# A change to a kernel

A Trainium2 kernel in Tile for eight cores. Each change is traced through the code before it is run; then its result is given, and at the end why.

## The inputs

From the reference program:

~~~python
kernel_name = 'mk_xattn_ffn_d1_seqx_r4_8fc46e'
~~~

The reference program's inputs, by name, type and shape, before any split over the cores:

~~~text
x: bfloat16 [16, 256, 256]
ctx_1024: bfloat16 [16, 256, 256]
L0_xattn_Wq: bfloat16 [256, 256]
L0_xattn_bq: bfloat16 [256]
L0_xattn_Wk: bfloat16 [256, 256]
L0_xattn_bk: bfloat16 [256]
L0_xattn_Wv: bfloat16 [256, 256]
L0_xattn_bv: bfloat16 [256]
L0_xattn_Wo: bfloat16 [256, 256]
L0_xattn_bo: bfloat16 [256]
L0_ffn_router_w: bfloat16 [8, 256]
L0_ffn_router_b: bfloat16 [8]
L0_ffn_expert_w: bfloat16 [8, 256, 256]
L0_ffn_expert_b: bfloat16 [8, 256]
~~~

## The kernel

This version passes the check below.

~~~python
from contextlib import ExitStack
import numpy as np
import ml_dtypes
import concourse.bass as bass
import concourse.tile as tile
from concourse import mybir
from concourse.libnrt import PhysicalAddress
from concourse.replica_groups import get_dma_mask_from_physical, logical_to_physical_core_id
BF = mybir.dt.bfloat16
F32 = mybir.dt.float32
U32 = mybir.dt.uint32
A = mybir.AluOpType
F = mybir.ActivationFunctionType
X = mybir.AxisListType.X
ET = mybir.EngineType
def input_shard_spec():
    s = (("core_a", "core_b", "hbm"), None, None)
    return {"x": s, "ctx_1024": s, "L0_ffn_expert_w": s, "L0_ffn_expert_b": (s[0], None)}
def _tables():
    e = np.arange(128)
    swap = (e // 16) * 16 + (e % 16 + 8) % 16
    ident = np.eye(128, dtype=np.float32)
    perm = ident[:, swap]
    d = e % 16
    inv = 1.0 / 10000.0 ** (2.0 * (d % 8) / 16.0)
    ang = inv[:, None] * np.arange(256)[None, :]
    cos, sin = np.cos(ang), np.sin(ang) * np.where(d < 8, -1.0, 1.0)[:, None]
    par = (e // 16) % 2
    pm = np.stack([par == 0, par == 1], 1).astype(np.float32)
    c0 = np.concatenate([ident, perm], 1).astype(ml_dtypes.bfloat16)
    c1 = np.concatenate([cos, sin], 1).astype(ml_dtypes.bfloat16)
    iota = np.tile(np.arange(8, dtype=np.uint32).view(np.float32), (128, 1))
    hm = (np.arange(128)[:, None] // 16 == np.arange(8)[None, :]).astype(np.float32)
    c2 = np.concatenate([pm, iota, hm], 1)
    return c0, c1, c2
class Sched:
    LAT = {"T": 0.2, "V": 0.1, "S": 0.1, "P": 0.1, "X": 0.0}
    def __init__(self):
        self.ops, self.bank = {}, {}
        self.src = {}
        self.nfill = self.nmiss = 0
        self.avail = {}
    def source(self, name, t):
        self.src[name] = t
    def op(self, name, engs, dur, fn, deps, alloc=None, free=None, cls="G", late=False, bonus=0.0):
        alts = [(engs, dur)] if isinstance(engs, str) else engs
        assert name not in self.ops and name not in self.src, name
        self.ops[name] = dict(name=name, alts=alts, fn=fn, deps=deps, alloc=alloc, free=free, cls=cls, late=late, bonus=bonus, idx=len(self.ops))
    def run(self):
        ops, src = self.ops, self.src
        users = {}
        for o in ops.values():
            for d in o["deps"]:
                assert d in ops or d in src, (o["name"], d)
                users.setdefault(d, []).append(o["name"])
        cp = {}
        def path(n):
            if n not in cp:
                a = ops[n]["alts"][0]
                cp[n] = a[1] + self.LAT[a[0]] + max([path(m) for m in users.get(n, [])] + [ops[n]["bonus"]])
            return cp[n]
        for n in ops:
            path(n)
        end, eng_of = dict(src), {}
        free_at = {e: self.avail.get(e, 0.0) for e in "TVSPX"}
        bank_at = {f"{c}{i}": 0.0 for c, k in (("S", 2), ("G", 4)) for i in range(k)}
        held = set()
        todo, order = set(ops), []
        while todo:
            cand = []
            for n in todo:
                o = ops[n]
                if any(d not in end for d in o["deps"]):
                    continue
                best = None
                for e, dur in o["alts"]:
                    t = free_at[e] if e != "X" else 0.0
                    for d in o["deps"]:
                        lat = 0.0 if d in src else (0.06 if e == eng_of[d] == "T" else self.LAT[eng_of[d]] + (0.03 if e == eng_of[d] == "V" else 0.0))
                        t = max(t, end[d] + lat)
                    bk = None
                    if o["alloc"]:
                        fr = [(max(bank_at[k], t), bank_at[k], k) for k in bank_at if k[0] in o["cls"] and k not in held]
                        if not fr:
                            continue
                        t, _, bk = min(fr)
                    if best is None or t + dur < best[1] + best[2]:
                        best = (e, t, dur, bk)
                if best:
                    cand.append((best, n))
            assert cand, ("stuck", sorted(todo)[:10], held)
            tmin = min(c[0][1] for c in cand)
            best, n = max((c for c in cand if c[0][1] <= tmin + 0.12), key=lambda c: (not ops[c[1]]["late"], cp[c[1]], -ops[c[1]]["idx"]))
            e, t, dur, bk = best
            o = ops[n]
            todo.remove(n)
            if e == "T" and self.fill:
                g = free_at["T"]
                spare = [k for k in bank_at if k not in held and k != bk and bank_at[k] <= g]
                while t - g > 0.2 and spare:
                    order.append((g, len(order), None, spare[-1], None))
                    self.nfill += 1
                    g += 0.25
                self.nmiss += t - g > 0.2
            if e != "X":
                free_at[e] = t + dur
            end[n], eng_of[n] = t + dur, e
            if bk:
                held.add(bk)
                self.bank[o["alloc"]] = bk
            if o["free"]:
                k = self.bank[o["free"]]
                held.discard(k)
                bank_at[k] = t + dur + 0.1
            order.append((t, len(order), n, e, dict(self.bank)))
        self.bank_log = order
        full = dict(self.bank)
        self.bank.clear()
        self.bank.update(full)
        for t, _, n, e, _b in sorted(order, key=lambda r: (r[0], r[1])):
            if n is None:
                self.fill(e)
            else:
                ops[n]["fn"](e)
        self.length = max(end.values())
        print("PRED", self.length, self.nfill, self.nmiss)
def kernel(tc, ins, outs):
    nc = tc.nc
    V, S, P, T = nc.vector, nc.scalar, nc.gpsimd, nc.tensor
    c0, c1, c2 = (nc.inline_tensor(t, name=f"ktab{i}") for i, t in enumerate(_tables()))
    x, ctx, out = ins["x"], ins["ctx_1024"], outs[0]
    outv = out[:, :, :].rearrange("(r c) (q p) d -> c q p r d", c=2, p=128)
    with ExitStack() as es:
        cp = es.enter_context(tc.sbuf_pool(name="cst", bufs=1))
        wk = es.enter_context(tc.sbuf_pool(name="wk", bufs=3))
        sm = es.enter_context(tc.sbuf_pool(name="sm", bufs=3))
        pp = es.enter_context(tc.psum_pool(name="pp", bufs=1))
        def w2(name):
            return ins[name][:, :].rearrange("(g p) d -> p g d", p=128)
        def t2(ap):
            return ap.rearrange("(q p) d -> p q d", p=128)
        banks = {f"S{i}": pp.tile([128, 1024], F32, name=f"S{i}") for i in range(2)}
        banks.update({f"G{i}": pp.tile([128, 512], F32, name=f"G{i}") for i in range(4)})
        k0 = cp.tile([128, 2, 128], BF, name="k0")
        tab = cp.tile([128, 2, 256], BF, name="tab")
        kf = cp.tile([128, 18], F32, name="kf")
        xs = [cp.tile([128, 2, 256], BF, name=f"xs{b}") for b in range(2)]
        cs = [cp.tile([128, 2, 256], BF, name=f"cs{b}") for b in range(2)]
        wraw = {n: cp.tile([128, 2, 256], BF, name=f"w{n}") for n in "qkvo"}
        ball = cp.tile([128, 256], BF, name="ball")
        bal2 = cp.tile([128, 256], BF, name="bal2")
        ebc = cp.tile([128, 2], BF, name="ebc")
        rw = cp.tile([8, 256], BF, name="rw")
        ew = cp.tile([128, 2, 256], BF, name="ew")
        ewT = cp.tile([128, 2, 256], BF, name="ewT")
        EW = cp.tile([128, 8, 2, 256], BF, name="EW")
        recv = cp.tile([128, 4, 8, 256], BF, name="recv")
        mh = cp.tile([128, 2], F32, name="mh")
        wz = cp.tile([128, 512], BF, name="wz")
        vx = [cp.tile([128, 2, 16, 17], BF, name=f"vx{b}") for b in range(2)]
        ident, perm = k0[:, 0, :], k0[:, 1, :]
        BQ, BK = range(2)
        BV, BO, BR = range(3)
        def sel(r, n):
            return ident[:, r : r + 1].to_broadcast([128, n])
        pmask = kf[:, 0:2]
        iotau = kf[:, 2:10].bitcast(U32)
        hmask = kf[:, 10:18]
        es.enter_context(tc.manual_schedule())
        SP = nc.sync
        SP.dma_start(out=xs[0][:], in_=t2(x[0]))
        S.dma_start(out=k0[:], in_=c0[:, :].rearrange("p (a b) -> p a b", a=2))
        V.memset(wz[:], 0.0)
        SP.dma_start(out=cs[0][:], in_=t2(ctx[0]))
        P.dma_start(out=wraw["k"][:], in_=w2("L0_xattn_Wk"))
        V.memset(ball[:], 0.0)
        V.memset(bal2[:], 0.0)
        V.memset(mh[:], -0.5)
        SP.dma_start(out=wraw["q"][:], in_=w2("L0_xattn_Wq"))
        S.dma_start(out=ball[BK : BK + 1, :], in_=ins["L0_xattn_bk"][:].unsqueeze(0))
        P.dma_start(out=ball[BQ : BQ + 1, :], in_=ins["L0_xattn_bq"][:].unsqueeze(0))
        SP.dma_start(out=tab[:], in_=c1[:, :].rearrange("p (a b) -> p a b", a=2))
        SP.dma_start(out=kf[:], in_=c2[:, :])
        SP.dma_start(out=wraw["v"][:], in_=w2("L0_xattn_Wv"))
        SP.dma_start(out=bal2[BV : BV + 1, :], in_=ins["L0_xattn_bv"][:].unsqueeze(0))
        SP.dma_start(out=cs[1][:], in_=t2(ctx[1]))
        SP.dma_start(out=xs[1][:], in_=t2(x[1]))
        SP.dma_start(out=ew[:], in_=ins["L0_ffn_expert_w"][0].rearrange("(c p) d -> p c d", p=128))
        SP.dma_start(out=ebc[:], in_=ins["L0_ffn_expert_b"][0].rearrange("(c p) -> p c", p=128))
        SP.dma_start(out=bal2[BO : BO + 1, :], in_=ins["L0_xattn_bo"][:].unsqueeze(0))
        SP.dma_start(out=bal2[BR : BR + 1, 0:8], in_=ins["L0_ffn_router_b"][:].unsqueeze(0))
        SP.dma_start(out=rw[:], in_=ins["L0_ffn_router_w"][:, :])
        SP.dma_start(out=wraw["o"][:], in_=w2("L0_xattn_Wo"))
        cc = es.enter_context(tc.collective(replica_groups=[list(range(8))], shared_outs=[recv[:], EW[:]], sems=5))
        def cpy(eng, o, i):
            if eng == "V":
                V.tensor_copy(o, i)
            elif eng == "S":
                S.activation(o, i, F.Copy)
            else:
                P.tensor_copy(o, i)
        def arms(engines):
            for arm in tc.SwitchCoreId(engines, n=128):
                node = arm.pa.node_id
                rank = arm.logical % 8
                base = arm.logical - rank
                yield arm, node, rank, base, logical_to_physical_core_id(base, node)
        def send():
            for arm, node, rank, base, dst in arms([ET.Pool]):
                if not rank:
                    cc.wait_entry_barrier(synchronizes=[recv[:]])
                    continue
                to = PhysicalAddress.from_phys(dst, node_id=node)
                mask = get_dma_mask_from_physical(arm.pa.phys, dst)
                for u in range(4):
                    cc.remote_dma(recv[:, u, rank, :], ys[u], remote_sem=cc.sems[u], pid=to.pnc, routing_id=to.rid, dma_engine_mask=mask)
        def collect():
            for arm, node, rank, base, dst in arms([ET.Pool, ET.SP]):
                if rank:
                    continue
                total = 0
                for r in range(1, 8):
                    src = logical_to_physical_core_id(base + r, node)
                    total += bin(get_dma_mask_from_physical(src, dst)).count("1")
                cc.wait_entry_barrier(synchronizes=[recv[:]])
                for u in range(4):
                    if u == 3:
                        SP.dma_start(out=out[0:2, :, :].rearrange("c (q p) d -> p (c q) d", p=128), in_=yall[:])
                    cc.wait_inc(cc.sems[u], total, acquire=[recv[:, u]])
                    SP.dma_start(out=outv[u // 2, u % 2][:, 1:8, :], in_=recv[:, u, 1:8, :])
        sch = Sched()
        sch.fill = lambda k: T.matmul(banks[k][:, 0:512], lhsT=wz[:, 0:128], rhs=wz[:], start=True, stop=True)
        op = sch.op
        B = sch.bank
        def fb(name):
            return banks[B[name]][:, 0:512]
        def hb(name):
            return banks[B[name]][:, 0:512].bitcast(BF)
        def sb(name, shape=(128, 2, 256)):
            return cp.tile(list(shape), BF, name=name)
        wT = {n: sb(f"{n}T") for n in "qk"}
        bcol = cp.tile([128, 2, 2], F32, name="bcol")
        ctxT = [sb(f"cT{b}") for b in range(2)]
        xhT = [sb(f"xT{b}") for b in range(2)]
        xh = [sb(f"xh{b}") for b in range(2)]
        kr = [sb(f"kr{b}") for b in range(2)]
        qT = [sb(f"qr{b}") for b in range(2)]
        kz = [sb(f"kz{b}", (128, 2, 2, 256)) for b in range(2)]
        vT = sb("vT")
        stx = [cp.tile([128, 6], F32, name=f"st{u}") for u in range(4)]
        mvx = [cp.tile([128, 8], F32, name=f"mv{u}") for u in range(4)]
        yall = cp.tile([128, 4, 256], BF, name="yall")
        ys = [yall[:, u, :] for u in range(4)]
        VS512 = [("V", 0.33), ("S", 0.48)]
        VS256 = [("V", 0.20), ("S", 0.27)]
        for n, t in dict(x0=2.4, k0=2.9, c0=3.2, wk=3.6, bqk=3.7, wq=4.0, tab=4.4, kf=4.45, wv=5.05, bv=5.1, c1=5.85, x1=6.25, ew=6.65, bo=7.0, rw=7.4, wo=8.1).items():
            sch.source(n, t)
        def bias_cols():
            def pe(e):
                for dc in range(2):
                    T.transpose(hb("bcol")[:, dc * 128 : dc * 128 + 128], ball[:, dc * 128 : dc * 128 + 128], ident)
            op("bcol.t", "T", 0.13, pe, ["bqk", "k0"], alloc="bcol")
            op("bcol", "V", 0.08, lambda e: V.tensor_copy(bcol[:], hb("bcol")[:, 0:256].rearrange("p (c r) -> p c r", c=2)[:, :, 0:2]), ["bcol.t"], free="bcol")
        def tr4(name, src, dst, deps):
            def pe(e):
                tv = hb(name)[:, 0:512].rearrange("p (c k q) -> p c k q", c=2, k=2)
                for k in range(2):
                    for dc in range(2):
                        T.transpose(tv[:, dc, k, :], src[:, k, dc * 128 : dc * 128 + 128], ident)
            op(name + ".t", "T", 0.26, pe, deps + ["k0"], alloc=name)
            op(name, VS512, 0, lambda e: cpy(e, dst[:, :, 0:256], hb(name)[:, 0:512].rearrange("p (c q) -> p c q", c=2)), [name + ".t"], free=name)
        def xprep(b, eng):
            for q in range(2):
                u = 2 * b + q
                m = mvx[u]
                def stats(e, u=u, q=q):
                    V.bn_stats(stx[u][:], xs[b][:, q, :])
                def aggr(e, u=u, m=m):
                    V.bn_aggr(m[:, 0:2], stx[u][:])
                def rstd(e, m=m):
                    P.tensor_scalar(m[:, 2:3], m[:, 1:2], 1e-5, None, A.add)
                    P.tensor_tensor(m[:, 3:4], m[:, 2:3], mh[:, 0:1], A.pow)
                def norm(e, m=m, q=q):
                    if e == "V":
                        V.tensor_scalar(xh[b][:, q, :], xs[b][:, q, :], m[:, 0:1], m[:, 3:4], A.subtract, A.mult)
                    else:
                        P.tensor_scalar(xh[b][:, q, :], xs[b][:, q, :], m[:, 5:6], m[:, 3:4], A.add, A.mult)
                def neg(e, m=m):
                    P.tensor_scalar(m[:, 5:6], m[:, 0:1], -1.0, None, A.mult)
                op(f"bn{u}", "V", 0.34, stats, [f"x{b}"])
                op(f"ag{u}", "V", 0.08, aggr, [f"bn{u}"])
                op(f"rs{u}", "P", 0.8, rstd, [f"ag{u}"])
                if eng == "P":
                    op(f"ng{u}", "P", 0.18, neg, [f"ag{u}"])
                op(f"xh{u}", eng, 0.26 if eng == "V" else 0.53, norm, [f"rs{u}"] + ([f"ng{u}"] if eng == "P" else []))
                op(f"sd{u}", "P", 0.14, lambda e, m=m: P.tensor_tensor(m[:, 4:5], m[:, 2:3], m[:, 3:4], A.mult), [f"rs{u}"])
            tr4(f"xT{b}", xh[b], xhT[b], [f"xh{2 * b}", f"xh{2 * b + 1}"])
        def rope(name, cls, src, nblk, bsel, cosb, sinb, res, evac, add, mm, deps):
            w = 256 // nblk
            raw, tm1, tm2 = (cp.tile([128, nblk, w], BF, name=f"{name}{x}") for x in "rcs")
            view = lambda k: fb(name)[:, k * 256 : k * 256 + 256].rearrange("p (n w) -> p n w", n=nblk)
            op(name + ".p", "T", 0.12 * 2 * (1 if nblk == 1 else 1.1), lambda e: mm(view(0)), deps, alloc=name, cls=cls)
            def ev(e):
                for i in range(nblk):
                    bp = bcol[:, bsel[i][0], bsel[i][1] : bsel[i][1] + 1]
                    if e == "S":
                        S.activation(raw[:, i, :], view(0)[:, i, :], F.Identity, bias=bp)
                    else:
                        V.tensor_scalar(raw[:, i, :], view(0)[:, i, :], bp, None, A.add)
            op(name + ".e", evac, 0.3, ev, [name + ".p", "bcol"])
            op(name + ".r", "T", 0.13, lambda e: T.matmul(fb(name)[:, 256:512], lhsT=perm, rhs=raw[:].rearrange("p n w -> p (n w)"), start=True, stop=True), [name + ".e", "k0"])
            op(name + ".c", [("V", 0.2), ("P", 0.62)] if add == "VP" else [("P", 0.62)] if add == "P" else [("V", 0.2)], 0,
               lambda e: (V if e == "V" else P).tensor_tensor(tm1[:], raw[:], cosb, A.mult), [name + ".e", "tab"])
            op(name + ".s", "V", 0.34, lambda e: V.tensor_tensor(tm2[:], view(1), sinb, A.mult), [name + ".r", "tab"], free=name)
            op(name, [("V", 0.2), ("P", 0.62)] if add == "VP" else [("P", 0.62)] if add == "P" else [("V", 0.2)], 0,
               lambda e: (V if e == "V" else P).tensor_tensor(res, tm1[:], tm2[:], A.add), [name + ".c", name + ".s"])
        def k_all(b, g, evac, add, mask, cls="G"):
            name = f"K{b}{g}"
            def mm(ps):
                for dc in range(2):
                    T.matmul(ps[:, 0, :], lhsT=wT["k"][:, dc, g * 128 : g * 128 + 128], rhs=ctxT[b][:, dc, :], start=dc == 0, stop=dc == 1)
            rope(name, cls, None, 1, [(g, BK)], tab[:, 0:1, :], tab[:, 1:2, :], kr[b][:, g : g + 1, :], evac, add, mm, ["Wk", f"cT{b}"])
            def km(e, par):
                if e == "V":
                    V.tensor_scalar(kz[b][:, g, par, :], kr[b][:, g, :], pmask[:, par : par + 1], None, A.mult)
                else:
                    P.tensor_scalar(kz[b][:, g, par, :], kr[b][:, g, :], pmask[:, par : par + 1], 1.0, A.mult, A.mult)
            for par in range(2):
                op(f"kz{b}{g}{par}", mask, 0.2, lambda e, par=par: km(e, par), [name, "kf"])
        def q_all(u, evac, add, cls="G"):
            b, q = divmod(u, 2)
            sl = slice(q * 128, q * 128 + 128)
            def mm(ps):
                for g in range(2):
                    for dc in range(2):
                        T.matmul(ps[:, g, :], lhsT=wT["q"][:, dc, g * 128 : g * 128 + 128], rhs=xhT[b][:, dc, sl], start=dc == 0, stop=dc == 1)
            cosb, sinb = (tab[:, i : i + 1, sl].to_broadcast([128, 2, 128]) for i in range(2))
            rope(f"Q{u}", cls, None, 2, [(0, BQ), (1, BQ)], cosb, sinb, qT[b][:, :, sl], evac, add, mm, ["Wq", f"xT{b}"])
        def v_all(b):
            name = f"V{b}"
            def view():
                return fb(name).rearrange("p (k e) -> p k e", k=2)
            def pe(e):
                pv = view()
                for k in range(2):
                    for dc in range(2):
                        T.matmul(pv[:, k, :], lhsT=ctxT[b][:, dc, k * 128 : k * 128 + 128], rhs=vT[:, dc, :], start=dc == 0, stop=False)
                    T.matmul(pv[:, k, :], lhsT=sel(BV, 128), rhs=bal2[:], start=False, stop=True)
            op(name + ".p", "T", 0.75, pe, ["WvT", f"cT{b}", "bv"], alloc=name)
            op(name, [("V", 0.6), ("S", 0.48)], 0, lambda e: cpy(e, vx[b][:, :, :, 0:16], view().rearrange("p k (h d) -> p k h d", d=16)), [name + ".p"], free=name)
        rm = cp.tile([8, 2], F32, name="rm")
        rc = cp.tile([8, 256], BF, name="rc")
        rcT = cp.tile([128, 2, 8], BF, name="rcT")
        boT = cp.tile([128, 2], BF, name="boT")
        woX = cp.tile([128, 2, 264], BF, name="woX")
        cb = cp.tile([128, 16], F32, name="cb")
        t0 = cp.tile([128, 4, 8], F32, name="t0")
        def router():
            op("r0", "V", 0.34, lambda e: V.tensor_reduce(rm[:, 0:1], rw[:], X, A.add), ["rw"])
            op("r1", "V", 0.07, lambda e: V.tensor_scalar(rm[:, 1:2], rm[:, 0:1], 1.0 / 256.0, None, A.mult), ["r0"])
            op("r2", "V", 0.2, lambda e: V.tensor_scalar(rc[:], rw[:], rm[:, 1:2], None, A.subtract), ["r1"])
            def pe1(e):
                t = hb("RT")
                for dc in range(2):
                    T.transpose(t[:, 256 + dc * 8 : 264 + dc * 8], rc[:, dc * 128 : dc * 128 + 128], ident[0:8, 0:8])
                    T.transpose(t[:, dc * 128 : dc * 128 + 128], bal2[:, dc * 128 : dc * 128 + 128], ident)
            op("r3", "T", 0.4, pe1, ["r2", "bo", "bv", "k0"], alloc="RT")
            op("r4", "V", 0.08, lambda e: V.tensor_copy(rcT[:].rearrange("p c e -> p (c e)"), hb("RT")[:, 256:272]), ["r3"])
            op("r5", "V", 0.08, lambda e: V.tensor_copy(boT[:], hb("RT")[:, 0:256].rearrange("p (c e) -> p c e", c=2)[:, :, BO]), ["r3", "r4"], free="RT")
            def pe2(e):
                ps = fb("RP")
                for dc in range(2):
                    for oc in range(2):
                        T.matmul(ps[:, dc * 8 : dc * 8 + 8], lhsT=wraw["o"][:, oc, dc * 128 : dc * 128 + 128], rhs=rcT[:, oc, :], start=oc == 0, stop=oc == 1)
                for oc in range(2):
                    T.matmul(ps[:, 16:24], lhsT=boT[:, oc : oc + 1].to_broadcast([128, 128]), rhs=rcT[:, oc, :], start=oc == 0, stop=oc == 1)
                T.matmul(ps[:, 24:32], lhsT=sel(BR, 128), rhs=bal2[:, 0:8], start=True, stop=True)
                for u in range(4):
                    b, q = divmod(u, 2)
                    o = 32 + u * 8
                    for dc in range(2):
                        T.matmul(ps[:, o : o + 8], lhsT=xhT[b][:, dc, q * 128 : q * 128 + 128], rhs=rcT[:, dc, :], start=dc == 0, stop=dc == 1)
            op("r6", "T", 0.4, pe2, ["r5", "wo", "xT0", "xT1"], alloc="RP")
            op("r7", "V", 0.08, lambda e: V.tensor_copy(woX[:, :, 256:264], fb("RP")[:, 0:16].rearrange("p (c e) -> p c e", c=2)), ["r6"])
            op("r8", "V", 0.08, lambda e: V.tensor_copy(cb[:], fb("RP")[:, 16:32]), ["r6"])
            def tz(e):
                for u in range(4):
                    o = 32 + u * 8
                    V.scalar_tensor_tensor(t0[:, u, :], fb("RP")[:, o : o + 8], mvx[u][:, 4:5], cb[:, 0:8], A.mult, A.add)
            op("r9", "V", 0.6, tz, ["r7", "r8", "sd0", "sd1", "sd2", "sd3"], free="RP")
        recs = cp.tile([128, 64], F32, name="recs")
        def slow_unit(u):
            b, qc = divmod(u, 2)
            with tc.sbuf_pool(name=f"slow{u}", bufs=1) as sp:
                onz = sp.tile([128, 256], BF, name="onz")
                km = sp.tile([128, 2, 256], BF, name="km")
                pz = sp.tile([128, 2, 256], BF, name="pz")
                pzT = sp.tile([128, 2, 2, 128], BF, name="pzT")
                mz = sp.tile([128, 2, 4], F32, name="mz")
                with tc.For_i(0, 8, 1) as i:
                    for g in range(2):
                        sp_, tp_, op_ = banks["G0"][:, 0:256], banks["G1"][:, 0:128].bitcast(BF), banks["G2"][:, 0:16]
                        V.tensor_scalar(km[:, g, :], kr[b][:, g, :], hmask[:, bass.ds(i, 1)], None, A.mult)
                        T.matmul(sp_, lhsT=qT[b][:, g, qc * 128 : qc * 128 + 128], rhs=km[:, g, :], start=True, stop=True)
                        V.tensor_reduce(mz[:, g, 0:1], sp_, X, A.max)
                        V.tensor_scalar(mz[:, g, 1:2], mz[:, g, 0:1], -0.25, None, A.mult)
                        S.activation(pz[:, g, :], sp_, F.Exp, bias=mz[:, g, 1:2], scale=0.25, accum_out=mz[:, g, 2:3])
                        V.reciprocal(mz[:, g, 3:4], mz[:, g, 2:3])
                        for kc in range(2):
                            T.transpose(tp_[:, kc * 128 : kc * 128 + 128], pz[:, g, kc * 128 : kc * 128 + 128], ident)
                        V.tensor_copy(pzT[:, g].rearrange("p c q -> p (c q)"), tp_)
                        vxf = vx[b][:].rearrange("p k h d -> p k (h d)")
                        for kc in range(2):
                            T.matmul(op_, lhsT=pzT[:, g, kc, :], rhs=vxf[:, kc, bass.ds(i * 17 + g * 136, 16)], start=kc == 0, stop=kc == 1)
                        V.tensor_scalar(onz[:, bass.ds(i * 16 + g * 128, 16)], op_, mz[:, g, 3:4], None, A.mult)
                s2 = Sched()
                for n_, k_ in (("w", "G0"), ("c", "G1"), ("y", "G2")):
                    B[f"{n_}_z{u}"] = k_
                tail(u, False, (s2, sp, onz))
                for o in s2.ops.values():
                    o["fn"](o["alts"][0][0])
        pts = [cp.tile([128, 2, 2, 2, 128], BF, name=f"pt{i}") for i in range(4)]
        def step(n):
            u, s = divmod(n, 4)
            b, qc = divmod(u, 2)
            g, jp = divmod(s, 2)
            pt = pts[n % 4]
            def scv():
                return banks[B[f"sc{n}"]][:].rearrange("p (r a k q) -> p r a k q", r=2, a=2, k=2)
            def score(e):
                sc = scv()
                for par in range(2):
                    for kc in range(2):
                        for rt in range(2):
                            j = 2 * jp + rt
                            T.matmul(
                                sc[:, rt, par, kc, :],
                                lhsT=kz[b][32 * j : 32 * j + 32, g, par, kc * 128 : kc * 128 + 128],
                                rhs=qT[b][32 * j : 32 * j + 32, g, qc * 128 : qc * 128 + 128],
                                start=True, stop=True, tile_position=(32 * j, 0),
                            )
            def pv(e):
                o_ps = fb(f"o{u}")[:, 0:272].rearrange("p (h d) -> p h d", d=17)
                for rt in range(2):
                    for par in range(2):
                        h = 8 * g + 2 * (2 * jp + rt) + par
                        for kc in range(2):
                            T.matmul(o_ps[:, h, :], lhsT=pt[:, rt, par, kc, :], rhs=vx[b][:, kc, h, :], start=kc == 0, stop=kc == 1)
            op(f"sc{n}", "T", 0.38, score, [f"kz{b}{g}0", f"kz{b}{g}1", f"Q{u}"] + ([f"sc{n - 1}"] if n else []), alloc=f"sc{n}", cls="S")
            op(f"ex{n}", "S", 0.91, lambda e: S.activation(pt[:], scv(), F.Exp, scale=0.25), [f"sc{n}"] + ([f"pv{n - 4}"] if n >= 4 else []), free=f"sc{n}")
            op(f"pv{n}", "T", 0.30, pv, [f"ex{n}", f"V{b}"] + ([f"pv{n - 1}"] if n else []), alloc=f"o{u}" if s == 0 else None)
        def tail(u, last=False, slow=None):
            b, qc = divmod(u, 2)
            cls = "GS" if last else "G"
            pool, fx, op = (cp, "", sch.op) if slow is None else (slow[1], "z", slow[0].op)
            f = lambda name, w, dt=F32: pool.tile([128, w], dt, name=f"{name}{fx}{u if slow is None else ''}")
            rec = recs[:, 16 * u : 16 * u + 16]
            s6, mv, rs, lg = f("s6", 6), f("mw", 4), f("rz", 2), f("lg", 8)
            mx, ix, sw, oh, mr, ex = f("mx", 8), f("ix", 8, U32), f("sw", 6), f("oh", 8, U32), f("mr", 8), f("ex", 8)
            on, x2, xgf_, oTf, xTf = (f("on", 256, BF) if slow is None else slow[2]), f("x2", 256), f("xg", 1024, BF), f("oT", 256, BF), f("xgT", 1024, BF)
            xg, oT, xT = xgf_[:].rearrange("p (g d) -> p g d", g=4), oTf[:].rearrange("p (c q) -> p c q", c=2), xTf[:].rearrange("p (g c q) -> p g c q", g=4, c=2)
            N = lambda s: f"{s}_{fx}{u}"
            ov = lambda: fb(f"o{u}")[:, 0:272].rearrange("p (h d) -> p h d", d=17)
            pw = lambda: fb(N("w"))
            if slow is None:
                op(N("rec"), "V", 0.17, lambda e: V.reciprocal(rec, ov()[:, :, 16]), [f"pv{4 * u + 3}"])
                op(N("on"), "V", 0.34, lambda e: V.tensor_tensor(on[:].rearrange("p (h d) -> p h d", d=16), ov()[:, :, 0:16], rec.unsqueeze(2).to_broadcast([128, 16, 16]), A.mult), [N("rec")], free=f"o{u}")
            def t_o(e):
                for dc in range(2):
                    T.transpose(hb(N("w"))[:, 528 + dc * 128 : 656 + dc * 128], on[:, dc * 128 : dc * 128 + 128], ident)
            op(N("oTt"), "T", 0.15, t_o, [N("on")] if slow is None else [], alloc=N("w"), cls=cls)
            op(N("oT"), VS256, 0, lambda e: cpy(e, oTf[:], hb(N("w"))[:, 528:784]), [N("oTt")])
            def wo(e):
                ps = pw()
                T.matmul(ps[:, 0:256], lhsT=sel(BO, 128), rhs=bal2[:], start=True, stop=False)
                T.matmul(ps[:, 0:256], lhsT=ident, rhs=xs[b][:, qc, :], start=False, stop=False)
                for dc in range(2):
                    T.matmul(ps[:, 0:256], lhsT=oT[:, dc, :], rhs=woX[:, dc, 0:256], start=False, stop=dc == 1)
                for dc in range(2):
                    T.matmul(ps[:, 256:264], lhsT=oT[:, dc, :], rhs=woX[:, dc, 256:264], start=dc == 0, stop=dc == 1)
            op(N("wo"), "T", 0.55, wo, [N("oT")] + (["WoT", "r9"] if slow is None else []))
            op(N("bn"), "V", 0.34, lambda e: V.bn_stats(s6[:], pw()[:, 0:256]), [N("wo")])
            op(N("x2"), "S", 0.27, lambda e: S.activation(x2[:], pw()[:, 0:256], F.Copy), [N("wo"), N("bn")])
            op(N("ag"), "V", 0.08, lambda e: V.bn_aggr(mv[:, 0:2], s6[:]), [N("bn")])
            op(N("lg"), "V", 0.08, lambda e: V.tensor_tensor(lg[:], pw()[:, 256:264], t0[:, u, :], A.add), [N("wo"), N("bn"), N("x2")], free=N("w"))
            def rstd(e):
                P.tensor_scalar(rs[:, 1:2], mv[:, 1:2], 1e-5, None, A.add)
                P.tensor_tensor(rs[:, 0:1], rs[:, 1:2], mh[:, 0:1], A.pow)
            def shift(e):
                P.tensor_tensor(mv[:, 2:3], rs[:, 1:2], rs[:, 0:1], A.mult)
                P.tensor_tensor(mv[:, 3:4], mv[:, 2:3], mv[:, 0:1], A.subtract)
            op(N("rs"), "P", 0.8, rstd, [N("ag")])
            op(N("nm"), "P", 0.35, shift, [N("rs")])
            op(N("lz"), "V", 0.14, lambda e: V.scalar_tensor_tensor(lg[:], lg[:], rs[:, 0:1], cb[:, 8:16], A.mult, A.add), [N("lg"), N("rs")])
            op(N("mx"), "V", 0.33, lambda e: V.max_with_indices(mx[:], ix[:], lg[:]), [N("lz")])
            op(N("mk"), "V", 0.08, lambda e: V.scalar_tensor_tensor(oh[:, 0:4], ix[:, 0:1].to_broadcast([128, 4]), 3, iotau[:, 0:4], A.bitwise_and, A.bitwise_xor), [N("mx")])
            op(N("nx"), "V", 0.07, lambda e: V.tensor_scalar(sw[:, 0:1], mx[:, 0:1], -1.0, None, A.mult), [N("mx")])
            op(N("mr"), "V", 0.13, lambda e: V.tensor_scalar(mr[:, 0:4], oh[:, 0:4], 0.0, rs[:, 0:1], A.is_equal, A.mult), [N("mk")])
            op(N("mn"), "V", 0.13, lambda e: V.tensor_scalar(mr[:, 4:8], mr[:, 0:4], mv[:, 3:4], None, A.mult), [N("mr"), N("nm")])
            def xgf(e, g):
                o, i = xg[:, g, :], x2[:]
                if e == "V":
                    V.tensor_scalar(o, i, mv[:, 3:4], mr[:, g : g + 1], A.add, A.mult)
                elif e == "S":
                    S.activation(o, i, F.Identity, bias=mr[:, 4 + g : 5 + g], scale=mr[:, g : g + 1])
                else:
                    P.tensor_scalar(o, i, mv[:, 3:4], mr[:, g : g + 1], A.add, A.mult)
            for g in range(4):
                op(N(f"xg{g}"), [("P", 0.53), ("V", 0.33), ("S", 0.49)], 0, lambda e, g=g: xgf(e, g), [N("x2"), N("mr"), N("mn")])
            op(N("ex"), "S", 0.29, lambda e: S.activation(ex[:], lg[:], F.Exp, bias=sw[:, 0:1], accum_out=sw[:, 2:3]), [N("nx")])
            op(N("sr"), "V", 0.08, lambda e: V.reciprocal(sw[:, 3:4], sw[:, 2:3]), [N("ex")])
            op(N("a1"), "V", 0.07, lambda e: V.scalar_tensor_tensor(sw[:, 5:6], ix[:, 0:1], 4.0, sw[:, 3:4], A.is_ge, A.mult), [N("sr")])
            op(N("a0"), "V", 0.07, lambda e: V.tensor_tensor(sw[:, 4:5], sw[:, 3:4], sw[:, 5:6], A.subtract), [N("a1")])
            def xt(e, g):
                for dc in range(2):
                    i = (2 * g + dc) * 128
                    T.transpose(hb(N("c"))[:, i : i + 128], xg[:, g, dc * 128 : dc * 128 + 128], ident)
            for g in range(4):
                op(N(f"xt{g}"), "T", 0.13, lambda e, g=g: xt(e, g), [N(f"xg{g}")] + ([N("xt0")] if g else []), alloc=N("c") if g == 0 else None, cls=cls)
            xf = xTf[:]
            if last:
                for h in range(2):
                    op(N(f"xe{h}"), VS512, 0, lambda e, h=h: cpy(e, xf[:, 512 * h : 512 * h + 512], hb(N("c"))[:, 512 * h : 512 * h + 512]), [N(f"xt{g}") for g in range(4)] + ([N("xe0")] if h else []), free=N("c") if h else None)
                xe = [N("xe0"), N("xe0"), N("xe1"), N("xe1")]
            else:
                op(N("xe"), [("V", 0.6), ("S", 0.9)], 0, lambda e: cpy(e, xf, hb(N("c"))), [N(f"xt{g}") for g in range(4)], free=N("c"))
                xe = [N("xe")] * 4
            ew4 = EW[:].rearrange("p (j g) c o -> p g c j o", j=2)
            def ymm(e, g, j):
                for dc in range(2):
                    T.matmul(fb(N("y"))[:, j], lhsT=xT[:, g, dc, :], rhs=ew4[:, g, dc], start=g == 0 and dc == 0, stop=g == 3 and dc == 1)
            def ymj(e, g, j):
                for dc in range(2):
                    T.matmul(fb(N(f"y{j}_"))[:, 0:256], lhsT=xT[:, g, dc, :], rhs=ew4[:, g, dc, j, :], start=g == 0 and dc == 0, stop=g == 3 and dc == 1)
            xgs = [N(f"xg{g}") for g in range(4)]
            if last:
                for j in range(2):
                    for g in range(4):
                        d = N(f"y{j}_{g - 1}") if g else (N("y0_3") if j else N("a0"))
                        op(N(f"y{j}_{g}"), "T", 0.25, lambda e, g=g, j=j: ymj(e, g, j), [xe[g], d] + ([] if slow else ["EW"]), alloc=N(f"y{j}_") if g == 0 else None, cls=cls)
                y0, y1 = (lambda: fb(N("y0_"))[:, 0:256]), (lambda: fb(N("y1_"))[:, 0:256])
                d0, d1, f0, f1 = N("y0_3"), N("y1_3"), N("y0_"), N("y1_")
            else:
                for g in range(4):
                    op(N(f"y{g}"), "T", 0.5, lambda e, g=g: ymm(e, g, slice(0, 512)), [xe[g]] + ([] if slow else ["EW"]) + ([N(f"y{g - 1}")] if g else []), alloc=N("y") if g == 0 else None, cls=cls)
                y0, y1 = (lambda: fb(N("y"))[:, 0:256]), (lambda: fb(N("y"))[:, 256:512])
                d0, d1, f0, f1 = N("y3"), N("y3"), None, N("y")
            op(N("z0"), "V", 0.4, lambda e: V.scalar_tensor_tensor(x2[:], y0(), sw[:, 4:5], x2[:], A.mult, A.add), [d0, N("a0")] + xgs, free=f0)
            op(N("z1"), "V", 0.4, lambda e: V.scalar_tensor_tensor(ys[u], y1(), sw[:, 5:6], x2[:], A.mult, A.add), [N("z0"), d1], free=f1, bonus=4.0 * (3 - u))
        one = cp.tile([128, 128], BF, name="one")
        def ones(e):
            P.memset(one[:], 1.0)
            for b in range(2):
                P.memset(vx[b][:, :, :, 16:17], 1.0)
        sch.avail["P"] = 2.2
        sch.avail["S"] = 3.0
        sch.avail["V"] = 0.9
        sch.avail["T"] = 3.0
        op("ones", "P", 0.3, ones, [], late=True)
        EV = [("S", 0.3), ("V", 0.34)]
        EV2 = [("S", 0.42), ("V", 0.44)]
        tr4("cT0", cs[0], ctxT[0], ["c0"])
        tr4("Wk", wraw["k"], wT["k"], ["wk"])
        bias_cols()
        xprep(0, "V")
        tr4("Wq", wraw["q"], wT["q"], ["wq"])
        k_all(0, 0, EV, "V", [("V", 0.2), ("P", 0.45)], cls="S")
        q_all(0, EV2, "V", cls="S")
        k_all(0, 1, EV, "V", [("V", 0.2), ("P", 0.45)])
        tr4("WvT", wraw["v"], vT, ["wv"])
        v_all(0)
        q_all(1, EV2, "VP")
        ews = cp.tile([128, 2], F32, name="ews")
        ewc = cp.tile([128, 2], F32, name="ewc")
        ew2 = sb("ew2")
        op("es", "V", 0.6, lambda e: V.tensor_reduce(ews[:], ew[:], X, A.add), ["ew"])
        op("ed", "V", 0.07, lambda e: V.tensor_tensor(ewc[:], ebc[:], ews[:], A.subtract), ["es"])
        op("ec", "V", 0.07, lambda e: V.tensor_scalar(ewc[:], ewc[:], 1.0 / 256.0, None, A.mult), ["ed"])
        def ewadd(e, c):
            if e == "V":
                V.tensor_scalar(ew2[:, c, :], ew[:, c, :], ewc[:, c : c + 1], None, A.add)
            else:
                P.tensor_scalar(ew2[:, c, :], ew[:, c, :], ewc[:, c : c + 1], 1.0, A.add, A.mult)
        for c in range(2):
            op(f"ew2{c}", [("V", 0.2), ("P", 0.5)], 0, lambda e, c=c: ewadd(e, c), ["ec"])
        tr4("ewT", ew2, ewT, ["ew20", "ew21"])
        def bcast(e):
            cc.remote_dma_broadcast_einops(
                EW[:].rearrange("p r c o -> p r (c o)"), ewT[:].rearrange("p c o -> p (c o)"), remote_sem=cc.sems[4], repeat="R p f -> S p R f"
            )
        op("bc", "P", 0.3, bcast, ["ewT"])
        op("bcw", "X", 4.5, lambda e: None, ["bc"])
        op("EW", "T", 0.1, lambda e: cc.wait_inc(cc.sems[4], 16, acquire=[EW[:]]), ["bcw"])
        tr4("cT1", cs[1], ctxT[1], ["c1"])
        xprep(1, "P")
        for g in range(2):
            k_all(1, g, EV, "VP", [("V", 0.2), ("P", 0.45)])
        v_all(1)
        q_all(2, EV2, "VP")
        q_all(3, EV2, "VP")
        router()
        tr4("WoT", wraw["o"], woX, ["wo"])
        for n in range(16):
            step(n)
        for u in range(4):
            tail(u, u == 3)
        for _ in range(6):
            T.matmul(banks["G3"][:], lhsT=wz[:, 0:128], rhs=wz[:], start=True, stop=True)
        ck = cp.tile([128, 6], F32, name="ck")
        okb = cp.tile([128, 2], BF, name="okb")
        cnt = cp.tile([1, 2], mybir.dt.int32, name="cnt")
        HI = 1.0e20
        def check(b):
            r, d = recs[:, 32 * b : 32 * b + 32], [f"rec_{2 * b}", f"rec_{2 * b + 1}"]
            op(f"c0{b}", "V", 0.1, lambda e: V.tensor_reduce(ck[:, 3 * b : 3 * b + 1], r, X, A.max), d)
            op(f"c1{b}", "V", 0.1, lambda e: V.tensor_reduce(ck[:, 3 * b + 1 : 3 * b + 2], r, X, A.min), d)
            op(f"c2{b}", "V", 0.07, lambda e: V.tensor_scalar(ck[:, 3 * b + 2 : 3 * b + 3], ck[:, 3 * b : 3 * b + 1], HI, None, A.is_le), [f"c0{b}"])
            op(f"c3{b}", "V", 0.07, lambda e: V.scalar_tensor_tensor(okb[:, b : b + 1], ck[:, 3 * b + 1 : 3 * b + 2], 1.0 / HI, ck[:, 3 * b + 2 : 3 * b + 3], A.is_ge, A.mult), [f"c1{b}", f"c2{b}"])
            def pe(e):
                for i in range(b + 1):
                    T.matmul(fb(f"c{b}")[:, 0:1], lhsT=one[:], rhs=okb[:, i : i + 1], start=i == 0, stop=i == b)
            op(f"c4{b}", "T", 0.1, pe, [f"c3{b}", "ones"], alloc=f"c{b}", cls="GS")
            op(f"c5{b}", "V", 0.07, lambda e: V.tensor_copy(cnt[:, b : b + 1], fb(f"c{b}")[0:1, 0:1]), [f"c4{b}"], free=f"c{b}")
        for b in range(2):
            check(b)
        sch.run()
        every = nc.values_load(cnt[0:1, 1:2], min_val=0, max_val=256)
        with tc.If(every == 256):
            send()
        with tc.If(every != 256):
            for u in range(4):
                slow_unit(u)
            send()
        collect()
~~~

## The check

Each version is built for the chip and then run in the instruction-level simulator with its race detector on. The run must end, and the outputs must be finite and agree with the reference within bounds. A version can fail by a data race, a semaphore race, a deadlock, NaN or inf, wrong values, a read of memory that it has not written, or a refusal by the build. The simulator fills memory that was never written with NaN and refuses most reads of bytes that still belong to an earlier tile. Tile gives a tile its slot at its first write; tiles of one tag take their slots in the order in which the code first writes them, while other ready work may be reordered; a deadlock over slots is found when the kernel is built. The race detector takes semaphore waits and drains, with what follows from them, as order. Queue order serves between TensorE's matmuls and transposes, except in the row-tile case below; on another engine it does not order a compute instruction's write after an earlier compute instruction's read, whatever the distance. It also counts as data races, when nothing orders them, two engines on one PSUM bank and 32-partition quadrant, reads included; two matmuls from different row tiles of one tiling mode into one bank and quadrant; and two Pool instructions in which different Q7 cores both read or both write the same 16 partitions, the cores being counted from each operand's start partition. A wait on an engine's compute instruction covers its earlier compute instructions. Most reads of SBUF or PSUM bytes last written under another tensor's name are refused, padding included.

## Change 1, to the kernel above

~~~diff
--- before.py
+++ after.py
@@ -606,28 +606,22 @@
             tail(u, u == 3)
         for _ in range(6):
             T.matmul(banks["G3"][:], lhsT=wz[:, 0:128], rhs=wz[:], start=True, stop=True)
-        ck = cp.tile([128, 6], F32, name="ck")
-        okb = cp.tile([128, 2], BF, name="okb")
-        cnt = cp.tile([1, 2], mybir.dt.int32, name="cnt")
+        ck = cp.tile([128, 64], F32, name="ck")
+        okb = cp.tile([128, 64], BF, name="okb")
+        cnt = cp.tile([1, 65], F32, name="cnt")
         HI = 1.0e20
-        def check(b):
-            r, d = recs[:, 32 * b : 32 * b + 32], [f"rec_{2 * b}", f"rec_{2 * b + 1}"]
-            op(f"c0{b}", "V", 0.1, lambda e: V.tensor_reduce(ck[:, 3 * b : 3 * b + 1], r, X, A.max), d)
-            op(f"c1{b}", "V", 0.1, lambda e: V.tensor_reduce(ck[:, 3 * b + 1 : 3 * b + 2], r, X, A.min), d)
-            op(f"c2{b}", "V", 0.07, lambda e: V.tensor_scalar(ck[:, 3 * b + 2 : 3 * b + 3], ck[:, 3 * b : 3 * b + 1], HI, None, A.is_le), [f"c0{b}"])
-            op(f"c3{b}", "V", 0.07, lambda e: V.scalar_tensor_tensor(okb[:, b : b + 1], ck[:, 3 * b + 1 : 3 * b + 2], 1.0 / HI, ck[:, 3 * b + 2 : 3 * b + 3], A.is_ge, A.mult), [f"c1{b}", f"c2{b}"])
-            def pe(e):
-                for i in range(b + 1):
-                    T.matmul(fb(f"c{b}")[:, 0:1], lhsT=one[:], rhs=okb[:, i : i + 1], start=i == 0, stop=i == b)
-            op(f"c4{b}", "T", 0.1, pe, [f"c3{b}", "ones"], alloc=f"c{b}", cls="GS")
-            op(f"c5{b}", "V", 0.07, lambda e: V.tensor_copy(cnt[:, b : b + 1], fb(f"c{b}")[0:1, 0:1]), [f"c4{b}"], free=f"c{b}")
-        for b in range(2):
-            check(b)
+        GOOD = int(np.float32(128 * 64).view(np.int32))
+        def within(e):
+            P.tensor_scalar(ck[:], recs[:], HI, None, A.is_le)
+            P.scalar_tensor_tensor(okb[:], recs[:], 1.0 / HI, ck[:], A.is_ge, A.mult)
+        op("ck0", "P", 0.45, within, [f"rec_{u}" for u in range(4)], bonus=20.0)
+        op("ck1", "T", 0.1, lambda e: T.matmul(fb("ck")[:, 0:64], lhsT=one[:], rhs=okb[:], start=True, stop=True), ["ck0", "ones"], alloc="ck", cls="GS", bonus=20.0)
+        op("ck2", "S", 0.25, lambda e: S.activation(cnt[:, 0:64], fb("ck")[0:1, 0:64], F.Copy, accum_out=cnt[:, 64:65]), ["ck1"], free="ck", bonus=20.0)
         sch.run()
-        every = nc.values_load(cnt[0:1, 1:2], min_val=0, max_val=256)
-        with tc.If(every == 256):
+        every = nc.values_load(cnt[0:1, 64:65].bitcast(mybir.dt.int32), min_val=0, max_val=GOOD)
+        with tc.If(every == GOOD):
             send()
-        with tc.If(every != 256):
+        with tc.If(every != GOOD):
             for u in range(4):
                 slow_unit(u)
             send()
~~~

### Trace

1. The diff, hunk by hunk.
 - `ck` grows from [128, 6] to [128, 64] F32, `okb` from [128, 2] to [128, 64] BF, and `cnt` from [1, 2] int32 to [1, 65] F32.
 - `check(b)` with its ops `c0b`..`c5b` and bank names `c0`, `c1` goes.
 - `GOOD` is the bit pattern of float 8192.
 - `ck0` puts two Pool instructions on `recs`, `ck`, `okb`.
 - `ck1` is one matmul into a bank named `ck`, class "GS".
 - `ck2` is a ScalarE Copy from that bank with `accum_out=cnt[:, 64:65]`.
 - All three new ops carry `bonus=20.0`.
 - `values_load` reads `cnt[0:1, 64:65]` as int32, and both `tc.If` compare against `GOOD`.

2. Tiles. `ck`, `okb` and `cnt` come from `cp` with `bufs=1`, each with its own name and created once. Growth is well under 1 KiB per partition. `ck` and `okb` are written in full before they are read. `cnt[:, 0:64]` and `cnt[:, 64:65]` are both outputs of one activation. No unwritten byte is read there.

3. Who writes `recs`? `rec_u` does `V.reciprocal(rec, ov()[:, :, 16])` with `rec = recs[:, 16 * u : 16 * u + 16]`: columns 0-15, 16-31, 32-47 and 48-63. `ck0` depends on `rec_0`..`rec_3`, so all 64 columns are written in emission order before the Pool read. Tile derives the V to Pool wait from the tile accesses. `recs` has no later writer, because the slow `tail` skips the `rec` op. No race here.

4. Names and scheduler. `assert name not in self.ops and name not in self.src`: sources include `c0`, `c1`, `k0`, `kf`; the new names are `ck0`..`ck2`. None collide. Bank name `ck` is distinct from the `c_u` of `N("c")`, and the bank is freed by `ck2`, the last reader. The removed `c0`, `c1` banks have no other user.

5. Does `bonus=20.0` leave the list scheduler stuck? `path` adds the bonus to `ck2`, so `ck1`, `ck0`, every `rec_u` and everything upstream (`pv`, `ex`, `sc`, K, Q, V) gains up to about 20. Tails and the router rank lower.
 - The G banks held by tails are `o_u`, `w_u`, `c_u`, `y_u`.
 - `o_u` is freed by `on_u`, which needs only `rec_u`.
 - `w_u` needs `WoT` and `r9`, and `r9` needs bank RP once.
 - For RP to starve, w0, w1 and w2 would have to be held along with a fourth bank. The router's `r6`, which takes RP, waits for `wo`, which arrives at 8.1, and for `xT0` and `xT1`, while w2 needs twelve exponentials of 0.91.
 - A candidate starts whenever it lies within 0.12 of the earliest one, so the router fills idle time.
 - `xe` frees `c_u` and `z1` frees `y_u`.

 No cycle is visible, and emission follows start times that respect the dependencies.

6. PSUM. `ck1` writes `fb("ck")[:, 0:64]`, 256 bytes in one bank, with `start=True, stop=True` as a single matmul. `lhsT=one[:]` is [128, 128] and `rhs=okb[:]` is [128, 64], both bf16. `one` is written by "ones", which is in the dependency list. `ck2` reads partition 0, columns 0-63. The PSUM page of the Trainium skill forbids two engines on one bank and quadrant at once; Tile orders same-bank pairs of two engines within a tensor, and fill matmuls are placed on banks not held in the plan. This closes.

7. Arithmetic. Element: (rec >= 1e-20) * (rec <= 1e20) = 1 for an ordinary denominator. First, middle and last columns each sum to 128 over partitions. Accumulating 64 columns gives 8192.0, exact in fp32. Its bits are 0x46000000 = 1174405120, which equals `GOOD`. The load sees that value, within `max_val`, and the first `If` is taken. If the sum were smaller, the positive float's bits would also be smaller and stay inside the range.

8. `ck2` operands. ScalarE reads PSUM and writes SBUF in fp32, start partition 0 on both sides. `accum_out` is used the same way by `op(N("ex"), "S", ...)`. Copy is a filler function, and the ScalarE page states that cheap functions such as copy appear in every set. The accumulator is fp32, so no low-precision accumulation arises. Closes.

9. Pool operands. `P.tensor_scalar(ck[:], recs[:], HI, None, A.is_le)`: SBUF in and out, immediate scalar, all starting at partition 0, so each core stays on its own 16 partitions. The second instruction reads `ck` that the same core wrote, and Tile adds its wait. No PSUM operand is present, which the GPSIMD page forbids. Races close.

10. Is `P.scalar_tensor_tensor` with `is_ge` an instruction that Pool takes? The printed kernel issues `scalar_tensor_tensor` only on V: `r9`, `lz`, `mk`, `a1`, `z0`, `z1` and the removed `c3b`. On Pool it issues `tensor_scalar`, `tensor_tensor`, `tensor_copy` and `memset`. The function `shift` computes `rs1 * rs0 - mean` on Pool as two `P.tensor_tensor` calls, where one scalar-tensor-tensor form with a pointer scalar would do. `norm` on Pool adds a separate `neg` so that `add` replaces `subtract`. Comparisons (`is_le`, `is_ge`, `is_equal`) also occur only on V. These choices fit a Pool that lacks the fused form or the comparison, though speed could explain them too. The Trainium skill does not say whether Pool accepts this instruction. The question stays open, and the diff moves precisely this operation from V to P.

11. Neighbours. On Pool, `ck0` may sit among `rs_3`, `nm_3` and `xg` of the last tail; they touch other tiles. `send()` follows inside the `If`, gated by the loaded value. Removing `check` removes V and T ops whose results fed only `cnt`. The remote protocol in `send` and `collect` is untouched, as are its semaphore totals.

12. Weighing. Data order, PSUM, the sum and the bit compare all close; the riskiest new access in those terms is the `recs` read by Pool, closed by the dependency list of `ck0`. What remains is the legality of the fused comparison on Pool, which would be met first of all, at the build. The workarounds in `shift` and `norm` tilt the forecast slightly toward a refusal, without certainty.

Verdict before the run: the build refuses it (chance of passing: 46 in 100).

### Result

The version was refused by the build.

~~~text
ValueError: I-815: Engine Pool is invalid for TensorScalarPtr instruction. Must be DVE. A scalar_tensor_tensor runs only on the Vector engine (DVE), and the compiler refuses the program. Use nc.vector.scalar_tensor_tensor
~~~

## Trying a fix

Step 10 found this fault: I-815 names Pool and TensorScalarPtr, which is the `P.scalar_tensor_tensor` in `within`, the only such call outside V. The product of both bound tests has to come from forms that Pool takes, `tensor_scalar` and `tensor_tensor`, so that the test stays one Pool op.

~~~diff
--- before.py
+++ after.py
@@ -607,5 +607,5 @@
         for _ in range(6):
             T.matmul(banks["G3"][:], lhsT=wz[:, 0:128], rhs=wz[:], start=True, stop=True)
-        ck = cp.tile([128, 64], F32, name="ck")
+        ck = cp.tile([128, 128], F32, name="ck")
         okb = cp.tile([128, 64], BF, name="okb")
         cnt = cp.tile([1, 65], F32, name="cnt")
@@ -613,6 +613,7 @@
         GOOD = int(np.float32(128 * 64).view(np.int32))
         def within(e):
-            P.tensor_scalar(ck[:], recs[:], HI, None, A.is_le)
-            P.scalar_tensor_tensor(okb[:], recs[:], 1.0 / HI, ck[:], A.is_ge, A.mult)
+            P.tensor_scalar(ck[:, 0:64], recs[:], HI, None, A.is_le)
+            P.tensor_scalar(ck[:, 64:128], recs[:], 1.0 / HI, None, A.is_ge)
+            P.tensor_tensor(okb[:], ck[:, 0:64], ck[:, 64:128], A.mult)
         op("ck0", "P", 0.45, within, [f"rec_{u}" for u in range(4)], bonus=20.0)
         op("ck1", "T", 0.1, lambda e: T.matmul(fb("ck")[:, 0:64], lhsT=one[:], rhs=okb[:], start=True, stop=True), ["ck0", "ones"], alloc="ck", cls="GS", bonus=20.0)
~~~

Pool gets two comparisons and one product, whose instruction forms it already runs elsewhere. The scheduled ops, engines and durations stay, so the plan stays. `ck` grows by 256 bytes per partition, and all operands start at partition 0. Still open are comparison operators on Pool, which the refusal did not name, and the load and comparison of 1174405120, which the refusal may have hidden. A pass is more likely than not. Chance of passing: 72 in 100.

The patched version passed the check.

The run confirms that Pool takes both comparisons and the product, and that the load and comparison of 1174405120, left open in the forecast, pass too, though the patched version was not run on a chip. The patch cures the fault for the check. The bounds test stays one Pool op. It gives up only the fused form and 256 bytes per partition, and the code shows no other place to mend.

## Why change 1 failed

The rule that decides the case comes from the build's message: the fused scalar-tensor-tensor form is an instruction of the Vector engine alone. The removed `c3b` issued the same fused compare-and-multiply on `V`, where `r9`, `lz`, `mk`, `a1`, `z0` and `z1` still issue the fused form with their own operators, and that kept the version before the change legal.

On a chip. The build refuses this version, so no program exists and nothing reaches a chip.

The trace in hindsight. The forecast was right. Step 10 decided it: it noted that `scalar_tensor_tensor` stood only on V and read `shift`, which uses two Pool `tensor_tensor` calls, as a workaround. It rested partly on a guess and left the question open.

Step 5 is loose on ranks. "Tails and the router rank lower" is too broad: `z1` of unit 0 carries a bonus of 12, so by `path` `r0` comes to about 24.7 and `on_0` to about 22.5, above `ck0` at 21.2 and `pv15` at about 22.0. Lying within 0.12 of the earliest start only makes a candidate eligible; the first by `late` and then by rank among those is started. Step 10 lists `tensor_copy` among what Pool issues, but no op passes "P" to `cpy`.

Step 3's four slices of 16 columns do fill `recs`, and step 7's sum and bit pattern hold on a recount.

The patched version settles step 10's other doubt, comparisons on Pool, since it keeps `is_le` and adds `is_ge` there. It also shows that the scheduling with `bonus=20.0` in step 5 is not stuck.

To carry over. When a change moves an operation from the Vector engine to Pool, check each instruction form, not only its operands and memory: `scalar_tensor_tensor` is refused on Pool, while `tensor_scalar` with `is_le` or `is_ge` and `tensor_tensor` with a multiply are accepted there on these F32 inputs.
